# A change to a kernel

A Trainium2 kernel in Tile. Each change is traced through the code before it is run; then its result is given, and at the end why.

## The kernel

This version passes the check below. Parts that the changes do not touch are left out, as marked.

~~~python
from contextlib import ExitStack
import concourse.bass as bass
import concourse.tile as tile
from concourse import mybir
# ... lines 5 to 11 stand in the diff
DRAM = bass.MemoryType.DRAM
# ... lines 13 to 19 stand in the diff
def conv_attn_hybrid(ctx: ExitStack, tc: tile.TileContext, x, w_in, conv_w, conv_b, w_xproj, w_dt, b_dt,
                     a_log, d_param, w_out, w_kv, q_proj, gate_w, gate_b, weight1, weight2, out):
    nc = tc.nc
    NB, C, HH, WW = x.shape
    T = HH * WW
    NBLK = T // L
    NCH = T // P
    DI = w_in.shape[1] // 2
    NH2 = DI // P
    R, N = w_dt.shape[0], a_log.shape[1]
    NX = R + 2 * N
    KC = conv_w.shape[1]
    HD = q_proj.shape[0]
    E = gate_w.shape[0]
    HID = weight1.shape[2]
    NHB = HID // P
    O = weight2.shape[2]
    GC = C // 32
    assert C == P and O == P and NH2 == 2 and T % L == 0 and 2 * E == P and NB % 2 == 0
    x_f = x.rearrange("b c h w -> b c (h w)")
    out_f = out.rearrange("b c h w -> b c (h w)")
    dram = ctx.enter_context(tc.tile_pool(name="dram", bufs=1, space=DRAM))
    t2_d = dram.tile([NB, C, T], F32, name="t2_d")
    g_d = dram.tile([NB // 2, P, T], F32, name="g_d")
    const = ctx.enter_context(tc.tile_pool(name="const", bufs=1))
    ident = const.tile([P, P], F32, name="ident")
    make_identity(nc, ident)
    ones = const.tile([P, P], F32, name="ones")
    nc.gpsimd.memset(ones, 1.0)
    mean_w = const.tile([P, P], F32, name="mean_w")
    nc.gpsimd.memset(mean_w, 1.0 / C)
    eps = const.tile([P, 1], F32, name="eps")
    nc.gpsimd.memset(eps, 1e-5)
    def chunk_mean(ps, src, blk):
        m = ps.tile([P, L], F32, tag="ps", name="mean_ps")
        nc.tensor.matmul(m, mean_w, src[:, bass.ts(blk, L)], start=True, stop=True)
        return m
    def token_rstd(act, ps, acc, pool, src):
        var = acc.tile([P, L], F32, tag="acc", name="var_ps")
        for blk in range(NBLK):
            m = chunk_mean(ps, src, blk)
            cen = pool.tile([P, L], F32, tag="cen", name="cen_s")
            nc.vector.tensor_tensor(cen, src[:, bass.ts(blk, L)], m, ALU.subtract)
            act(cen, cen, AF.Square)
            for c in range(L // P):
                k = blk * (L // P) + c
                nc.tensor.matmul(var[:, k : k + 1], cen[:, bass.ts(c, P)], mean_w[:, 0:1], start=True, stop=True)
        rstd = pool.tile([P, NCH], F32, tag="rstd", name="rstd")
        act(rstd, var[:, :NCH], AF.Sqrt, bias=eps)
        nc.vector.reciprocal(rstd, rstd)
        return rstd
    def layer_norm(ps, pool, dst, src, rstd, blk):
        m = chunk_mean(ps, src, blk)
        nc.vector.tensor_tensor(dst, src[:, bass.ts(blk, L)], m, ALU.subtract)
        diag = pool.tile([P, L // P, P], F32, tag="diag", name="diag")
        for c in range(L // P):
            k = blk * (L // P) + c
            nc.gpsimd.tensor_scalar(diag[:, c, :], ident, rstd[:, k : k + 1], None, ALU.mult)
        r = ps.tile([P, L], F32, tag="ps", name="rstd_ps")
        nc.tensor.matmul(r, ones, diag.rearrange("p c t -> p (c t)"), start=True, stop=True)
        nc.vector.tensor_tensor(dst, dst, r, ALU.mult)
    with ExitStack() as st:
        wp = st.enter_context(tc.tile_pool(name="wp", bufs=1))
# ... lines 83 to 92 stand in the diff
        nc.gpsimd.affine_select(out=gm3, in_=gm3, compare_op=ALU.is_ge, fill=0.0, base=0,
# ... lines 94 to 107 stand in the diff
        wdt = wp.tile([R, DI], F32, name="wdt")
        wo = wp.tile([P, NH2, C], F32, name="wo")
        a_neg = wp.tile([P, NH2, N], F32, name="a_neg")
        cb = wp.tile([P, NH2], F32, name="cb")
        bdt = wp.tile([P, NH2], F32, name="bdt")
# ... lines 113 to 119 stand in the diff
        nc.sync.dma_start(wo, w_out.rearrange("(a p) j -> p a j", p=P))
        nc.sync.dma_start(a_neg, a_log.rearrange("(a p) n -> p a n", p=P))
        with nc.allow_non_contiguous_dma(reason="three small vectors"):
            nc.sync.dma_start(cb, conv_b.rearrange("(a p) -> p a", p=P))
            nc.sync.dma_start(bdt, b_dt.rearrange("(a p) -> p a", p=P))
            nc.sync.dma_start(dpar, d_param.rearrange("(a p) -> p a", p=P))
# ... lines 126 to 131 stand in the diff
            nc.sync.dma_start(cw, conv_w.partition_broadcast(P))
            for k in range(KC):
                nc.vector.tensor_tensor(wc[:, k, :], wxs, cw[:, :, k], ALU.mult)
            qn = prep.tile([HD, P], F32, name="qn")
# ... lines 136 to 144 stand in the diff
                for g in range(HD // 4):
                    tp = ps.tile([P, 4, P], F32, tag="ps", name="kvt_ps")
                    for h in range(4):
# ... lines 148 to 374 stand in the diff
        ps = st.enter_context(tc.tile_pool(name="rps", bufs=4, space=PSUM))
        acc = st.enter_context(tc.tile_pool(name="racc", bufs=1, space=PSUM))
        lps = st.enter_context(tc.tile_pool(name="lps", bufs=1, space=PSUM))
        big = st.enter_context(tc.tile_pool(name="big", bufs=1))
        tp_ = st.enter_context(tc.tile_pool(name="tp", bufs=2))
        rp_ = st.enter_context(tc.tile_pool(name="rp", bufs=2))
        gn = rp_.tile([E, C], F32, name="gn", bufs=1)
        nc.sync.dma_start(gn, gate_w)
        gt_ps = ps.tile([P, L], F32, tag="ps", name="gt_ps")
        nc.tensor.transpose(gt_ps[:, :E], gn, ident[:E, :E])
        gt = rp_.tile([P, E], F32, name="gt", bufs=1)
        nc.vector.tensor_copy(gt, gt_ps[:, :E])
        gb = rp_.tile([P, 1], F32, name="gb", bufs=1)
        for j in range(2):
            nc.sync.dma_start(gb[j * E : (j + 1) * E, :], gate_b.unsqueeze(1))
        for pr in range(NB // 2):
            xn2, rstd = [], []
            for j in range(2):
                t = tp_.tile([P, T], F32, tag=f"t{j}", name=f"t_{pr}_{j}")
                for i in range(4):
                    sl = bass.ts(i, T // 4)
                    nc.sync.dma_start(t[:, sl], t2_d[2 * pr + j, :, sl])
                xn2.append(t)
                rstd.append(token_rstd(nc.scalar.activation, ps, acc, rp_, t))
            lg = big.tile([P, T], F32, tag="lg", name="lg")
            for i in range(NBLK):
                lp = lps.tile([P, L], F32, tag="lp", name="lp")
                for j in range(2):
                    dst = xn2[j][:, bass.ts(i, L)]
                    layer_norm(ps, rp_, dst, xn2[j], rstd[j], i)
                    nc.tensor.matmul(lp[j * E : (j + 1) * E, :], gt, dst, start=True, stop=True)
                nc.scalar.activation(lg[:, bass.ts(i, L)], lp, AF.Identity, bias=gb)
            top = rp_.tile([P, 8], F32, tag="top", name="top")
            nc.vector.max(top, lg)
            neg = rp_.tile([P, 1], F32, tag="neg", name="neg")
            nc.vector.tensor_scalar(neg, top[:, 0:1], -1.0, None, ALU.mult)
            g = big.tile([P, T], F32, tag="g", name="g")
            den = rp_.tile([P, 1], F32, tag="sden", name="sden")
            nc.scalar.activation(g, lg, AF.Exp, bias=neg, accum_out=den)
            nc.vector.reciprocal(den, den)
            rep = big.tile([P, T], F32, tag="rep", name="rep")
            nc.vector.match_replace(out=rep, in_to_replace=top, in_values=lg, imm_value=NEG)
            nc.vector.tensor_tensor(rep, rep, lg, ALU.not_equal)
            nc.vector.scalar_tensor_tensor(g, g, den, rep, ALU.mult, ALU.mult)
            nc.sync.dma_start(g_d[pr], g)
            pl = [acc.tile([P, L], F32, tag=f"pl{j}", name=f"pl{j}") for j in range(2)]
            for k in range(NCH):
                tps = ps.tile([P, 4, P], F32, tag="ps", name="tps")
                for j in range(2):
                    nc.tensor.transpose(tps[:, j, :], xn2[j][:, bass.ts(k, P)], ident)
                nc.tensor.transpose(tps[:, 2, :], g[:, bass.ts(k, P)], ident)
                tt = rp_.tile([P, 3, P], F32, tag="tt", name="tt")
# ... lines 427 to 432 left out
    ot = ff.tile([P, NB, E], F32, name="ot")
    with ExitStack() as st:
        ps = st.enter_context(tc.tile_pool(name="eps", bufs=2, space=PSUM))
        wpool = st.enter_context(tc.tile_pool(name="ew", bufs=2))
        ep = st.enter_context(tc.tile_pool(name="ep", bufs=1))
        hp = st.enter_context(tc.tile_pool(name="hp", bufs=2))
        EG = 4
# ... lines 440 to 445 left out
        for k in range(NHB):
            tp = ps.tile([P, L], F32, tag="ps", name="b1_ps")
            nc.tensor.transpose(tp[:, :E], b1n[:, bass.ts(k, P)], ident[:E, :E])
            nc.vector.tensor_copy(b1t[:, :, k], tp[:, :E])
        tp = ps.tile([P, L], F32, tag="ps", name="b2_ps")
        nc.tensor.transpose(tp[:, :E], b2n, ident[:E, :E])
        nc.vector.tensor_copy(b2t, tp[:, :E])
        for e0 in range(0, E, EG):
# ... lines 454 to 458 left out
            hps = ps.tile([P, EG * NHB, NB], F32, tag="hps", name="hps")
            for e in range(EG):
                for k in range(NHB):
                    nc.tensor.matmul(hps[:, e * NHB + k, :], w1[:, e, bass.ts(k, P)], pooled[:, e0 + e, :],
                                     start=True, stop=True)
            hs = hp.tile([P, EG * NHB, NB], F32, tag="hs", name="hs")
            bias = b1t[:, e0 : e0 + EG, :].rearrange("p e k -> p (e k)").unsqueeze(2)
# ... lines 466 to 474 left out
    with ExitStack() as st:
        ps = st.enter_context(tc.tile_pool(name="cps", bufs=4, space=PSUM))
        cp = st.enter_context(tc.tile_pool(name="cp", bufs=2))
        for pr in range(NB // 2):
            tp = ps.tile([P, L], F32, tag="ps", name="on_ps")
            nc.tensor.transpose(tp[:, :P], ot[:, 2 * pr : 2 * pr + 2, :].rearrange("p b e -> p (b e)"), ident)
            on = cp.tile([P, O], F32, tag="on", name="on")
# ... lines 482 to 484 left out
            for j in range(2):
# ... lines 486 to 488 left out
                rows = slice(j * E, (j + 1) * E)
                for i in range(NBLK):
                    sl = bass.ts(i, L)
                    fp = ps.tile([P, L], F32, tag="ps", name="f_ps")
# ... lines 493 to 498 left out
def kernel(**inputs):
# ... lines 500 to 505 left out
    arrays, args = {}, []
    for name in _INS:
        a = _np.ascontiguousarray(inputs[name])
        arrays[f"in_{name}_dram"] = a
        args.append(nc.dram_tensor(f"in_{name}_dram", a.shape, _mybir.dt.from_np(a.dtype), kind="ExternalInput").ap())
    args.append(nc.dram_tensor("out_0_dram", inputs["x"].shape, _mybir.dt.float32, kind="ExternalOutput").ap())
# ... lines 512 to 515 left out
~~~

## The check

Each version is built for the chip and then run in the instruction-level simulator with its race detector on. The run must end, and the outputs must be finite and agree with the reference within bounds. A version can fail by a data race, a semaphore race, a deadlock, NaN or inf, wrong values, a read of memory that it has not written, or a refusal by the build. The simulator fills memory that was never written with NaN and refuses most reads of bytes that still belong to an earlier tile. Tile gives a tile its slot at its first write; tiles of one tag take their slots in the order in which the code first writes them, while other ready work may be reordered; a deadlock over slots is found when the kernel is built.

## Change 1, to the kernel above

~~~diff
--- before.py
+++ after.py
@@ -5,7 +5,7 @@
 from concourse.masks import make_identity
 from concourse._compat import with_exitstack
 F32 = mybir.dt.float32
-I32 = mybir.dt.int32
+BF16 = mybir.dt.bfloat16
 AF = mybir.ActivationFunctionType
 ALU = mybir.AluOpType
 PSUM = bass.MemoryType.PSUM
@@ -13,7 +13,14 @@
 P = 128
 L = 512
 NEG = -3.0e38
+OFF = -1.0e30
 EXP_LN = "natural_log_exp_and_others"
+class InOrder:
+    def __init__(self, tc, engine):
+        self.tc, self.engine = tc, engine
+    def __getattr__(self, name):
+        f = getattr(self.engine, name)
+        return lambda *args, **kw: self.tc.keep_in_program_order(f(*args, **kw))
 def bc(ap, shape):
     return ap.to_broadcast(list(shape))
 @with_exitstack
@@ -83,10 +90,13 @@
         ps = st.enter_context(tc.tile_pool(name="ps", bufs=3, space=PSUM))
         acc = st.enter_context(tc.tile_pool(name="acc", bufs=1, space=PSUM))
         yps = st.enter_context(tc.tile_pool(name="yps", bufs=1, space=PSUM))
-        aps = st.enter_context(tc.tile_pool(name="aps", bufs=2, space=PSUM))
-        tri = wp.tile([P, P], F32, name="tri")
-        nc.gpsimd.affine_select(out=tri, in_=ones, compare_op=ALU.is_ge, fill=0.0, base=0,
-                                pattern=[[1, P]], channel_multiplier=-1)
+        bps = st.enter_context(tc.tile_pool(name="bps", bufs=1, space=PSUM))
+        PE, DVE, ACT, POOL = (InOrder(tc, e) for e in (nc.tensor, nc.vector, nc.scalar, nc.gpsimd))
+        cmat = wp.tile([P, P], F32, name="cmat")
+        nc.vector.tensor_tensor(cmat, ident, mean_w, ALU.subtract)
+        identb = wp.tile([P, P], BF16, name="identb")
+        nc.vector.tensor_copy(identb, ident)
+        maskb = wp.tile([P, P], BF16, name="maskb")
         gmat = wp.tile([P, P], F32, name="gmat")
         nc.gpsimd.memset(gmat, 1.0 / GC)
         gm3 = gmat.rearrange("p (g j) -> p g j", j=GC)
@@ -94,14 +104,6 @@
                                 pattern=[[-GC, P // GC], [0, GC]], channel_multiplier=1)
         nc.gpsimd.affine_select(out=gm3, in_=gm3, compare_op=ALU.is_ge, fill=0.0, base=GC - 1,
                                 pattern=[[GC, P // GC], [0, GC]], channel_multiplier=-1)
-        sel = wp.tile([P, HD, P], F32, name="sel")
-        nc.gpsimd.memset(sel, 0.0)
-        nc.gpsimd.affine_select(out=sel, in_=sel, compare_op=ALU.not_equal, fill=1.0, base=0,
-                                pattern=[[1, HD], [0, P]], channel_multiplier=-1)
-        onehot = wp.tile([P, HD, HD], F32, name="onehot")
-        nc.gpsimd.memset(onehot, 0.0)
-        nc.gpsimd.affine_select(out=onehot, in_=onehot, compare_op=ALU.not_equal, fill=1.0, base=0,
-                                pattern=[[1, HD], [-1, HD]], channel_multiplier=0)
         wc = wp.tile([P, KC, DI], F32, name="wc")
         wz = wp.tile([P, DI], F32, name="wz")
         wx = wp.tile([P, NH2, NX], F32, name="wx")
@@ -113,7 +115,18 @@
         dpar = wp.tile([P, NH2], F32, name="dpar")
         wk = wp.tile([P, HD, P], F32, name="wk")
         wv = wp.tile([P, HD, P], F32, name="wv")
-        q1 = wp.tile([P, HD, HD], F32, name="q1")
+        q1 = wp.tile([P, 4, 2, 32], F32, name="q1")
+        e1 = wp.tile([P, L // P * 4, 2, 32], F32, name="e1")
+        lh = wp.tile([P, 4, L], F32, name="lh")
+        rh = wp.tile([P, 4, L], F32, name="rh")
+        carry = wp.tile([P, P], F32, name="carry")
+        negc = wp.tile([P, 1], F32, name="negc")
+        nc.vector.memset(negc, NEG)
+        nc.vector.memset(q1, 0.0)
+        nc.vector.memset(e1, 0.0)
+        nc.vector.memset(carry, 0.0)
+        nc.vector.memset(lh, -1.0)
+        nc.vector.memset(rh, 1.0)
         nc.sync.dma_start(wz, w_in[:, DI:])
         nc.sync.dma_start(wx, w_xproj.rearrange("(a p) j -> p a j", p=P))
         nc.sync.dma_start(wdt, w_dt)
@@ -126,6 +139,11 @@
         nc.scalar.activation(a_neg, a_neg, AF.Exp)
         nc.vector.tensor_scalar(a_neg, a_neg, -1.0, None, ALU.mult)
         with tc.tile_pool(name="prep", bufs=1) as prep:
+            mask = prep.tile([P, P], F32, name="mask")
+            nc.gpsimd.memset(mask, 0.0)
+            nc.gpsimd.affine_select(out=mask, in_=mask, compare_op=ALU.is_ge, fill=OFF, base=0,
+                                    pattern=[[1, P]], channel_multiplier=-1)
+            nc.vector.tensor_copy(maskb, mask)
             wxs = prep.tile([P, DI], F32, name="wxs")
             nc.sync.dma_start(wxs, w_in[:, :DI])
             cw = prep.tile([P, DI, KC], F32, name="cw")
@@ -136,9 +154,8 @@
             nc.sync.dma_start(qn, q_proj)
             qt_ps = ps.tile([P, L], F32, tag="ps", name="qt_ps")
             nc.tensor.transpose(qt_ps[:, :HD], qn, ident[:HD, :HD])
-            qt = prep.tile([P, HD], F32, name="qt")
-            nc.vector.tensor_copy(qt, qt_ps[:, :HD])
-            nc.vector.tensor_tensor(q1, onehot, bc(qt.unsqueeze(2), [P, HD, HD]), ALU.mult)
+            for g in range(2):
+                nc.vector.tensor_copy(q1[:, :, g, g], qt_ps[:, 4 * g : 4 * g + 4])
             kvn = prep.tile([P, HD, 2, C], F32, name="kvn")
             nc.sync.dma_start(kvn, w_kv.rearrange("(h d two) c -> d h two c", h=HD, two=2))
             for j, dst in ((0, wk), (1, wv)):
@@ -148,227 +165,429 @@
                         nc.tensor.transpose(tp[:, h, :], kvn[:, 4 * g + h, j, :], ident)
                     nc.vector.tensor_copy(dst[:, bass.ts(g, 4), :], tp)
         xp = st.enter_context(tc.tile_pool(name="xp", bufs=2))
-        up = st.enter_context(tc.tile_pool(name="up", bufs=2))
+        xbp = st.enter_context(tc.tile_pool(name="xbp", bufs=2))
+        xsp = st.enter_context(tc.tile_pool(name="xsp", bufs=1))
         mp = st.enter_context(tc.tile_pool(name="mp", bufs=2))
         m1 = st.enter_context(tc.tile_pool(name="m1", bufs=1))
-        np_ = st.enter_context(tc.tile_pool(name="np", bufs=4))
-        bcp = st.enter_context(tc.tile_pool(name="bcp", bufs=2))
-        at = st.enter_context(tc.tile_pool(name="at", bufs=2))
+        dap = st.enter_context(tc.tile_pool(name="dap", bufs=7))
+        hp_ = st.enter_context(tc.tile_pool(name="hp", bufs=2))
+        bcp = st.enter_context(tc.tile_pool(name="bcp", bufs=3))
+        tmp = st.enter_context(tc.tile_pool(name="tmp", bufs=5))
+        vp_ = st.enter_context(tc.tile_pool(name="vp", bufs=L // P))
         a1 = st.enter_context(tc.tile_pool(name="a1", bufs=1))
         stp = st.enter_context(tc.tile_pool(name="stp", bufs=2))
         bcd = st.enter_context(tc.tile_pool(name="bcd", bufs=3, space=DRAM))
-        def act(*args, **kw):
-            tc.keep_in_program_order(nc.scalar.activation(*args, **kw))
-        rd = a1.tile([P, L], F32, name="rd")
-        carry = a1.tile([P, P], F32, name="carry")
-        nc.vector.memset(rd, 0.0)
-        nc.vector.memset(carry, 0.0)
-        def load(b):
-            u = up.tile([P, KC - 1 + T], F32, tag="u", name=f"u_{b}")
-            nc.gpsimd.memset(u[:, : KC - 1], 0.0)
+        NK = NB * NBLK
+        blocks, gn, res, att = {}, {}, {}, {}
+        def load_exp():
+            tc.keep_in_program_order(nc.scalar.preload_act_table_set(EXP_LN))
+        def softplus(out_, in_, bias):
+            ACT.activation(out_, in_, AF.Softplus, bias=bias)
+        def bank(name):
+            return ps.tile([P, L], F32, tag="ps", name=name)
+        def short(name):
+            return tmp.tile([P, L], F32, tag="tmp", name=name)
+        def gn_load(b, i):
+            if i == 0:
+                gn[b] = dict(stats=stp.tile([P, NBLK, 6], F32, tag="stats", name="stats"))
+            t = xsp.tile([P, L], F32, tag="xs", name="xs")
+            nc.sync.dma_start(t, x_f[b, :, bass.ts(i, L)])
+            gn[b]["t"] = t
+        def gn_stats(b, i):
+            DVE.bn_stats(gn[b]["stats"][:, i, :], gn[b]["t"])
+        def gn_end(b):
+            mv = stp.tile([P, 2], F32, tag="mv", name="mv")
+            DVE.bn_aggr(mv, gn[b]["stats"].rearrange("p a b -> p (a b)"))
+            gp = bank("gn_ps")
+            PE.matmul(gp[:, 0:1], gmat, mv[:, 0:1], start=True, stop=True)
+            gs = stp.tile([P, 4], F32, tag="gs", name="gs")
+            DVE.tensor_copy(gs[:, 0:1], gp[:, 0:1])
+            DVE.tensor_tensor(gs[:, 1:2], mv[:, 0:1], gs[:, 0:1], ALU.subtract)
+            DVE.tensor_tensor(gs[:, 1:2], gs[:, 1:2], gs[:, 1:2], ALU.mult)
+            DVE.tensor_tensor(gs[:, 1:2], gs[:, 1:2], mv[:, 1:2], ALU.add)
+            gp2 = bank("gn_ps2")
+            PE.matmul(gp2[:, 0:1], gmat, gs[:, 1:2], start=True, stop=True)
+            ACT.activation(gs[:, 2:3], gp2[:, 0:1], AF.Ln, bias=eps)
+            ACT.activation(gs[:, 3:4], gs[:, 2:3], AF.Exp, scale=-0.5)
+            gn[b]["gs"] = gs
+        def load_block(k):
+            b, i = divmod(k, NBLK)
+            t = xbp.tile([P, KC - 1 + L], F32, tag="xb", name="xb")
+            if i == 0:
+                POOL.memset(t[:, : KC - 1], 0.0)
+                nc.sync.dma_start(t[:, KC - 1 :], x_f[b, :, :L])
+            else:
+                nc.sync.dma_start(t, x_f[b, :, i * L - (KC - 1) : (i + 1) * L])
+            blocks[k] = dict(k=k, b=b, i=i, xb=t)
+        def norm_block(k):
+            w = blocks[k]
+            t, gs = w["xb"], gn[w["b"]]["gs"]
+            t = t[:, KC - 1 :] if w["i"] == 0 else t
+            POOL.tensor_scalar(t, t, gs[:, 0:1], gs[:, 3:4], ALU.subtract, ALU.mult)
+        def conv(k, a):
+            w = blocks[k]
+            pt = w[f"xs{a}"] = bank("xs_ps")
+            for t in range(KC):
+                PE.matmul(pt, wc[:, t, bass.ts(a, P)], w["xb"][:, t : t + L], start=(t == 0), stop=(t == KC - 1))
+        def conv_silu(k):
+            w = blocks[k]
+            xc = w["xc"] = mp.tile([P, NH2, L], F32, tag="xc", name="xc")
+            for a in range(NH2):
+                ACT.activation(xc[:, a, :], w[f"xs{a}"], AF.Silu, bias=cb[:, a : a + 1])
+        def gate_silu(k):
+            w = blocks[k]
+            z = w["z"] = m1.tile([P, NH2, L], F32, tag="z", name="z")
+            for a in range(NH2):
+                pt = bank("z_ps")
+                PE.matmul(pt, wz[:, bass.ts(a, P)], w["xb"][:, KC - 1 :], start=True, stop=True)
+                ACT.activation(z[:, a, :], pt, AF.Silu)
+        def xproj(k):
+            w = blocks[k]
+            pt = bank("dbl_ps")
+            for a in range(NH2):
+                PE.matmul(pt[:NX, :], wx[:, a, :], w["xc"][:, a, :], start=(a == 0), stop=(a == NH2 - 1))
+            dbl = w["dbl"] = m1.tile([NX, L], F32, tag="dbl", name="dbl")
+            ACT.copy(dbl, pt[:NX, :])
+            bcs = w["bcs"] = bcd.tile([2 * N, L], F32, tag="bcs", name="bcs")
+            nc.sync.dma_start(bcs, dbl[R:, :])
+        def delta(k):
+            w = blocks[k]
+            d = w["delta"] = mp.tile([P, NH2, L], F32, tag="delta", name="delta")
+            for a in range(NH2):
+                pt = bank("dt_ps")
+                PE.matmul(pt, wdt[:, bass.ts(a, P)], w["dbl"][:R, :], start=True, stop=True)
+                softplus(d[:, a, :], pt, bdt[:, a : a + 1])
+        def delta_x(k):
+            w = blocks[k]
+            du = w["du"] = mp.tile([P, NH2, L], F32, tag="du", name="du")
+            POOL.tensor_tensor(du, w["delta"], w["xc"], ALU.mult)
+        def skip(k):
+            xc = blocks[k]["xc"]
+            for a in range(NH2):
+                ACT.activation(xc[:, a, :], xc[:, a, :], AF.Copy, scale=dpar[:, a : a + 1])
+        def load_bc(k, n):
+            w = blocks[k]
+            t = w["bc", n] = bcp.tile([P, 2, L], F32, tag="bc", name="bct")
+            nc.sync.dma_start(t, w["bcs"][n : n + N + 1 : N, :].partition_broadcast(P))
+        def decay(k, n):
+            w = blocks[k]
+            da = w["da", n] = dap.tile([P, NH2, L], F32, tag="da", name="da")
+            for a in range(NH2):
+                ACT.activation(da[:, a, :], w["delta"][:, a, :], AF.Exp, scale=a_neg[:, a, n : n + 1])
+        def scan(k, n):
+            w = blocks[k]
+            b, i = w["b"], w["i"]
+            if n == 0 and i == 0:
+                gn[b]["state"] = stp.tile([P, N, NH2], F32, tag="state", name="state")
+            bt, da = w.pop(("bc", n)), w["da", n]
+            bx = bps.tile([P, NH2, L], F32, tag="bx", name="bx")
+            DVE.tensor_tensor(bx, w["du"], bc(bt[:, 0:1, :], [P, NH2, L]), ALU.mult)
+            h = w["h", n] = hp_.tile([P, NH2, L], F32, tag="h", name="h")
+            for a in range(NH2):
+                DVE.tensor_tensor_scan(h[:, a, :], da[:, a, :], bx[:, a, :],
+                                       0.0 if i == 0 else gn[b]["state"][:, n, a : a + 1], ALU.mult, ALU.add)
+            POOL.tensor_tensor(da, h, bc(bt[:, 1:2, :], [P, NH2, L]), ALU.mult)
+        def keep_state(k, n):
+            w = blocks[k]
+            h = w.pop(("h", n))
+            if w["i"] < NBLK - 1:
+                ACT.copy(gn[w["b"]]["state"][:, n, :], h[:, :, L - 1])
+        def add_y(k, n):
+            w = blocks[k]
+            if n < 0:
+                w["y"] = yps.tile([P, L // P, DI], F32, tag="y", name="y_ps")
+                src = w["xc"]
+            else:
+                src = w.pop(("da", n))
+            for c in range(L // P):
+                for a in range(NH2):
+                    PE.matmul(w["y"][:, c, bass.ts(a, P)], src[:, a, bass.ts(c, P)], ident,
+                              start=(n < 0 and c % 2 == 0 and a == 0), stop=(n == N - 1),
+                              is_transpose=True, skip_group_check=True)
+        def take_y(k):
+            w = blocks[k]
+            yt = w["yt"] = m1.tile([P, L // P, DI], F32, tag="yt", name="yt")
+            for c in range(0, L // P, 2):
+                ACT.copy(yt[:, c : c + 2, :], w["y"][:, c : c + 2, :])
+        def turn_y(k):
+            w = blocks[k]
+            for a in range(NH2):
+                yb = w[f"yb{a}"] = bank("yb_ps")
+                for c in range(L // P):
+                    PE.transpose(yb[:, bass.ts(c, P)], w["yt"][:, c, bass.ts(a, P)], ident)
+        def gate(k):
+            w = blocks[k]
+            for a in range(NH2):
+                DVE.tensor_tensor(w["z"][:, a, :], w[f"yb{a}"], w["z"][:, a, :], ALU.mult)
+        def out_proj(k):
+            w = blocks[k]
+            w["o"] = bank("o_ps")
+            for a in range(NH2):
+                PE.matmul(w["o"], wo[:, a, :], w["z"][:, a, :], start=(a == 0), stop=(a == NH2 - 1))
+        def load_residual(b):
+            res[b] = xp.tile([P, T], F32, tag="xt", name="xt")
+            nc.sync.dma_start(res[b], x_f[b])
+        def residual(k):
+            w = blocks.pop(k)
+            o = short("o")
+            ACT.copy(o, w["o"])
+            J = L // HH
+            xv = res[w["b"]].rearrange("p (i j) -> p j i", j=WW)[:, w["i"] * J : (w["i"] + 1) * J, :]
+            POOL.tensor_tensor(xv, xv, o.rearrange("p (j i) -> p j i", j=J), ALU.add)
+        def where(m):
+            b, i = divmod(m, NBLK)
+            return b, i, res[b][:, bass.ts(i, L)]
+        def ln_center(m):
+            b, i, xs = where(m)
+            s = att[m] = dict(cen=bank("cen_ps"))
+            PE.matmul(s["cen"], cmat, xs, start=True, stop=True)
+            s["sq"] = short("sq")
+            ACT.activation(s["sq"], s["cen"], AF.Square)
+        def ln_scale(m):
+            s = att[m]
+            var = bank("var_ps")
+            PE.matmul(var, mean_w, s.pop("sq"), start=True, stop=True)
+            s["rstd"] = short("rstd")
+            ACT.activation(s["rstd"], var, AF.Ln, bias=eps)
+            ACT.activation(s["rstd"], s["rstd"], AF.Exp, scale=-0.5)
+        def ln_apply(m):
+            s = att[m]
+            s["xn"] = a1.tile([P, L], F32, tag="xn", name="xn", bufs=2)
+            DVE.tensor_tensor(s["xn"], s.pop("cen"), s.pop("rstd"), ALU.mult)
+        def key(m, h):
+            s = att[m]
+            kp = bank("k_ps")
+            PE.matmul(kp, wk[:, h, :], s["xn"], start=True, stop=True)
+            s["kt", h] = short("kt")
+            ACT.activation(s["kt", h], kp, AF.Silu)
+        def score(m, g):
+            s = att[m]
+            if g == 0:
+                s["s"] = acc.tile([P, L], F32, tag="acc", name="s_ps")
             for j in range(4):
-                nc.sync.dma_start(u[:, KC - 1 + j * (T // 4) : KC - 1 + (j + 1) * (T // 4)],
-                                  x_f[b, :, bass.ts(j, T // 4)])
-            stats = stp.tile([P, NBLK, 6], F32, tag="stats", name="stats")
-            for i in range(NBLK):
-                nc.vector.bn_stats(stats[:, i, :], u[:, KC - 1 + i * L : KC - 1 + (i + 1) * L])
-            mv = stp.tile([P, 2], F32, tag="mv", name="mv")
-            nc.vector.bn_aggr(mv, stats.rearrange("p a b -> p (a b)"))
-            gp = ps.tile([P, L], F32, tag="ps", name="gn_ps")
-            nc.tensor.matmul(gp[:, 0:1], gmat, mv[:, 0:1], start=True, stop=True)
-            gs = stp.tile([P, 4], F32, tag="gs", name="gs")
-            nc.vector.tensor_copy(gs[:, 0:1], gp[:, 0:1])
-            nc.vector.tensor_tensor(gs[:, 1:2], mv[:, 0:1], gs[:, 0:1], ALU.subtract)
-            nc.vector.tensor_tensor(gs[:, 1:2], gs[:, 1:2], gs[:, 1:2], ALU.mult)
-            nc.vector.tensor_tensor(gs[:, 1:2], gs[:, 1:2], mv[:, 1:2], ALU.add)
-            gp2 = ps.tile([P, L], F32, tag="ps", name="gn_ps2")
-            nc.tensor.matmul(gp2[:, 0:1], gmat, gs[:, 1:2], start=True, stop=True)
-            nc.vector.tensor_copy(gs[:, 2:3], gp2[:, 0:1])
-            state = stp.tile([P, N, NH2], F32, tag="state", name="state")
-            return dict(b=b, u=u, gs=gs, state=state)
-        def group_norm(s):
-            u, gs = s["u"], s["gs"]
-            act(gs[:, 2:3], gs[:, 2:3], AF.Sqrt, bias=eps)
-            nc.vector.reciprocal(gs[:, 3:4], gs[:, 2:3])
-            for i in range(NBLK):
-                ui = u[:, KC - 1 + i * L : KC - 1 + (i + 1) * L]
-                nc.vector.tensor_scalar(ui, ui, gs[:, 0:1], gs[:, 3:4], ALU.subtract, ALU.mult)
-        def load_residual(s):
-            s["x"] = xp.tile([P, T], F32, tag="xt", name="xt")
-            nc.gpsimd.dma_start(s["x"], x_f[s["b"]])
-        def ssm_conv(s, i):
-            u = s["u"]
-            xc = mp.tile([P, NH2, L], F32, tag="xc", name="xc")
-            for a in range(NH2):
-                pt = ps.tile([P, L], F32, tag="ps", name="xs_ps")
-                for k in range(KC):
-                    nc.tensor.matmul(pt, wc[:, k, bass.ts(a, P)], u[:, i * L + k : i * L + k + L],
-                                     start=(k == 0), stop=(k == KC - 1))
-                act(xc[:, a, :], pt, AF.Silu, bias=cb[:, a : a + 1])
-            dbl_ps = ps.tile([P, L], F32, tag="ps", name="dbl_ps")
-            for a in range(NH2):
-                nc.tensor.matmul(dbl_ps[:NX, :], wx[:, a, :], xc[:, a, :], start=(a == 0), stop=(a == NH2 - 1))
-            dbl = m1.tile([NX, L], F32, tag="dbl", name="dbl")
-            nc.vector.tensor_copy(dbl, dbl_ps[:NX, :])
-            bcs = bcd.tile([2 * N, L], F32, tag="bcs", name="bcs")
-            nc.sync.dma_start(bcs, dbl[R:, :])
-            return dict(s=s, i=i, xc=xc, dbl=dbl, bcs=bcs)
-        def ssm_delta(w):
-            delta = mp.tile([P, NH2, L], F32, tag="delta", name="delta")
-            du = mp.tile([P, NH2, L], F32, tag="du", name="du")
-            w["delta"], w["du"] = delta, du
-            for a in range(NH2):
-                pt = ps.tile([P, L], F32, tag="ps", name="dt_ps")
-                nc.tensor.matmul(pt, wdt[:, bass.ts(a, P)], w["dbl"][:R, :], start=True, stop=True)
-                act(delta[:, a, :], pt, AF.Softplus, bias=bdt[:, a : a + 1])
-            nc.vector.tensor_tensor(du, delta, w["xc"], ALU.mult)
-        def ssm_scan(w, n):
-            i, state = w["i"], w["s"]["state"]
-            if n == 0:
-                w["y"] = yps.tile([P, NH2, L], F32, tag="y", name="y_ps")
-            if n % 2 == 0:
-                w["bt"] = bcp.tile([P, 2, L], F32, tag="bt", name="bt")
-                nc.sync.dma_start(w["bt"], w["bcs"][n : n + 2, :].partition_broadcast(P))
-                w["ct"] = bcp.tile([P, 2, L], F32, tag="ct", name="ct")
-                nc.sync.dma_start(w["ct"], w["bcs"][N + n : N + n + 2, :].partition_broadcast(P))
-            one = slice(n % 2, n % 2 + 1)
-            h = np_.tile([P, NH2, L], F32, tag="h", name="h")
-            nc.vector.tensor_tensor(h, w["du"], bc(w["bt"][:, one, :], [P, NH2, L]), ALU.mult)
-            for a in range(NH2):
-                da = aps.tile([P, L], F32, tag="da", name="da")
-                act(da, w["delta"][:, a, :], AF.Exp, scale=a_neg[:, a, n : n + 1])
-                nc.vector.tensor_tensor_scan(h[:, a, :], da, h[:, a, :],
-                                             0.0 if i == 0 else state[:, n, a : a + 1], ALU.mult, ALU.add)
-            if i < NBLK - 1:
-                nc.gpsimd.tensor_copy(state[:, n, :], h[:, :, L - 1])
-            nc.gpsimd.tensor_tensor(h, h, bc(w["ct"][:, one, :], [P, NH2, L]), ALU.mult)
-            for a in range(NH2):
-                nc.tensor.matmul(w["y"][:, a, :], ident, h[:, a, :], start=(n == 0), stop=(n == N - 1))
-        def ssm_out(w):
-            i, s = w["i"], w["s"]
-            y = m1.tile([P, NH2, L], F32, tag="yo", name="y")
-            for a in range(NH2):
-                pt = ps.tile([P, L], F32, tag="ps", name="z_ps")
-                nc.tensor.matmul(pt, wz[:, bass.ts(a, P)], s["u"][:, KC - 1 + i * L : KC - 1 + (i + 1) * L],
-                                 start=True, stop=True)
-                z = m1.tile([P, L], F32, tag="z", name="z")
-                act(z, pt, AF.Silu)
-                ya = y[:, a, :]
-                nc.vector.scalar_tensor_tensor(ya, w["xc"][:, a, :], dpar[:, a : a + 1], w["y"][:, a, :],
-                                               ALU.mult, ALU.add)
-                nc.vector.tensor_tensor(ya, ya, z, ALU.mult)
-            o_ps = ps.tile([P, L], F32, tag="ps", name="o_ps")
-            for a in range(NH2):
-                nc.tensor.matmul(o_ps, wo[:, a, :], y[:, a, :], start=(a == 0), stop=(a == NH2 - 1))
-            J = L // HH
-            xv = s["x"].rearrange("p (i j) -> p j i", j=WW)[:, i * J : (i + 1) * J, :]
-            nc.vector.tensor_tensor(xv, xv, o_ps.rearrange("p (j i) -> p j i", j=J), ALU.add)
-        def attn_silu(s, i):
+                PE.matmul(s["s"][32 * j : 32 * j + 32, :], q1[:, j, g, :], s.pop(("kt", 4 * g + j)),
+                          start=(g == 0), stop=(g == 1))
+        def score_max(m):
+            b, i = divmod(m, NBLK)
+            s = att[m]
             if i == 0:
-                s["rstd"] = token_rstd(act, ps, acc, at, s["x"])
-            xn = at.tile([P, L], F32, tag="xn", name="xn")
-            layer_norm(ps, at, xn, s["x"], s["rstd"], i)
-            s_ps = acc.tile([P, L], F32, tag="acc", name="s_ps")
+                gn[b]["mx"] = stp.tile([P, 1], F32, tag="mx0", name="mx0")
+                gn[b]["den"] = stp.tile([P, 1], F32, tag="den0", name="den0")
+            s["le"] = a1.tile([P, L], F32, tag="le", name="le")
+            ACT.copy(s["le"], s["s"])
+            mx = s["mx"] = a1.tile([P, L], F32, tag="mx", name="mx")
+            DVE.tensor_tensor_scan(mx, bc(negc, [P, L]), s["s"], NEG if i == 0 else gn[b]["mx"], ALU.max, ALU.max)
+            DVE.tensor_copy(gn[b]["mx"], mx[:, L - 1 : L])
+            POOL.tensor_tensor(s["le"], s["le"], mx, ALU.subtract)
+            for u in range(2):
+                for q in range(2):
+                    r = 64 * u + 32 * q
+                    nc.sync.dma_start(lh[64 * u : 64 * u + 1, 2 * q : 2 * q + 2, :], s["le"][r : r + 2, :])
+        def score_exp(m):
+            s = att[m]
+            s["e"] = a1.tile([P, L], F32, tag="e", name="e")
+            ACT.activation(s["e"], s.pop("le"), AF.Exp)
+        def score_sum(m):
+            b, i = divmod(m, NBLK)
+            s = att[m]
+            DVE.tensor_tensor_scan(s["mx"], bc(ones[:, 0:1], [P, L]), s["e"], 0.0 if i == 0 else gn[b]["den"],
+                                   ALU.mult, ALU.add)
+            DVE.tensor_copy(gn[b]["den"], s["mx"][:, L - 1 : L])
+            et = bank("et_ps")
+            for c in range(L // P):
+                PE.transpose(et[:, bass.ts(c, P)], s["e"][:, bass.ts(c, P)], ident)
+            etv = et.rearrange("p (n q) -> p n q", q=32)[:, :, 0:2]
+            ACT.copy(e1.rearrange("p n g q -> p n (g q)")[:, :, 0::33], etv)
+        def score_log(m):
+            s = att[m]
+            ACT.activation(s["mx"], s["mx"], AF.Ln)
+            for u in range(2):
+                for q in range(2):
+                    r = 64 * u + 32 * q
+                    nc.sync.dma_start(rh[64 * u + 1 : 64 * u + 2, 2 * q : 2 * q + 2, :], s["mx"][r : r + 2, :])
+            ACT.activation(s["e"], s.pop("mx"), AF.Exp, scale=-1.0)
+        def value(m, c, g):
+            s = att[m]
+            if g == 0:
+                s["v", c] = vp_.tile([P, HD, P], F32, tag="v", name="v")
+            hs = bass.ts(g, 4)
+            vp = ps.tile([P, 4, P], F32, tag="ps", name="v_ps")
+            PE.matmul(vp.rearrange("p h d -> p (h d)"), s["xn"][:, bass.ts(c, P)],
+                      wv[:, hs, :].rearrange("p h d -> p (h d)"), start=True, stop=True)
+            ACT.activation(s["v", c][:, hs, :], vp, AF.Silu)
+        def weights(m, c):
+            s = att[m]
+            wm = s["wm", c] = a1.tile([P, 2, 2, 2, P], F32, tag="wm", name="wm", bufs=2)
+            for u in range(2):
+                rows = slice(64 * u, 64 * u + 2)
+                rp = bank("w_ps")
+                PE.matmul(rp, identb, bc(maskb.unsqueeze(1), [P, 4, P]), start=True, stop=True)
+                for x in range(4):
+                    PE.matmul(rp[:, bass.ts(x, P)], lh[rows, x, bass.ts(c, P)], rh[rows, x, bass.ts(c, P)],
+                              start=False, stop=True, skip_group_check=True)
+                ACT.activation(wm[:, u].rearrange("p q g t -> p (q g t)"), rp, AF.Exp)
+        def attend(m, c):
+            b, i = divmod(m, NBLK)
+            s = att[m]
+            if c == 0:
+                s["o"] = acc.tile([P, L], F32, tag="acc", name="ao_ps")
+            first, last = i == 0 and c == 0, i == NBLK - 1 and c == L // P - 1
+            cols, v, wm = bass.ts(c, P), s.pop(("v", c)), s.pop(("wm", c))
             for h in range(HD):
-                kp = ps.tile([P, L], F32, tag="ps", name="k_ps")
-                nc.tensor.matmul(kp, wk[:, h, :], xn, start=True, stop=True)
-                kt = at.tile([P, L], F32, tag="kt", name="kt")
-                act(kt, kp, AF.Silu)
-                nc.tensor.matmul(s_ps[:HD, :], q1[:, h, :], kt, start=(h == 0), stop=(h == HD - 1))
-            s["sc"] = a1.tile([HD, L], F32, tag="sc", name="sc")
-            nc.vector.tensor_copy(s["sc"], s_ps[:HD, :])
-            s["v"] = []
-            for c in range(L // P):
-                v = at.tile([P, HD, P], F32, tag="v", name="v", bufs=L // P)
-                for g in range(HD // 4):
-                    hs = bass.ts(g, 4)
-                    vp = ps.tile([P, 4, P], F32, tag="ps", name="v_ps")
-                    nc.tensor.matmul(vp.rearrange("p h d -> p (h d)"), xn[:, bass.ts(c, P)],
-                                     wv[:, hs, :].rearrange("p h d -> p (h d)"), start=True, stop=True)
-                    act(v[:, hs, :], vp, AF.Silu)
-                s["v"].append(v)
-        def attn_weights(s, i):
-            if i == 0:
-                s["mx"] = stp.tile([HD, 1], F32, tag="mx0", name="mx0")
-                s["den"] = stp.tile([HD, 1], F32, tag="den0", name="den0")
-            sc = s["sc"]
-            mx = a1.tile([HD, L], F32, tag="mx", name="mx")
-            nc.vector.tensor_tensor_scan(mx, sc, sc, NEG if i == 0 else s["mx"], ALU.max, ALU.max)
-            nc.vector.tensor_copy(s["mx"], mx[:, L - 1 : L])
-            nc.vector.tensor_tensor(sc, sc, mx, ALU.subtract)
-            act(sc, sc, AF.Exp)
-            nc.vector.tensor_tensor_scan(mx, bc(ones[:HD, 0:1], [HD, L]), sc, 0.0 if i == 0 else s["den"],
-                                         ALU.mult, ALU.add)
-            nc.vector.tensor_copy(s["den"], mx[:, L - 1 : L])
-            nc.vector.reciprocal(rd[:HD, :], mx)
-            et_ps = ps.tile([P, L], F32, tag="ps", name="et_ps")
-            for c in range(L // P):
-                nc.tensor.transpose(et_ps[:, bass.ts(c, HD)], sc[:, bass.ts(c, P)], ident[:HD, :HD])
-            s["et"] = a1.tile([P, L // P, HD], F32, tag="et", name="et")
-            nc.vector.tensor_copy(s["et"].rearrange("p c h -> p (c h)"), et_ps[:, : L // P * HD])
-        def attn_out(s, i):
-            o_ps = acc.tile([P, L], F32, tag="acc", name="ao_ps")
-            for c in range(L // P):
-                cols = bass.ts(c, P)
-                v = s["v"][c]
-                wm = at.tile([P, HD, P], F32, tag="wm", name="wm")
-                for g in range(HD // 4):
-                    hs = bass.ts(g, 4)
-                    rp = ps.tile([P, 4, P], F32, tag="ps", name="r_ps")
-                    for h in range(4):
-                        nc.tensor.matmul(rp[:, h, :], sel[:, 4 * g + h, :], rd[:, cols], start=True, stop=True)
-                    nc.vector.tensor_tensor(wm[:, hs, :], rp, bc(tri.unsqueeze(1), [P, 4, P]), ALU.mult)
-                nc.gpsimd.tensor_tensor(v, v, bc(s["et"][:, c, :].unsqueeze(2), [P, HD, P]), ALU.mult)
-                first = i == 0 and c == 0
-                last = i == NBLK - 1 and c == L // P - 1
-                if not first:
-                    nc.tensor.matmul(o_ps[:, cols], carry, rd[:, cols], start=True, stop=False)
-                for h in range(HD):
-                    nc.tensor.matmul(o_ps[:, cols], v[:, h, :], wm[:, h, :], start=(first and h == 0),
-                                     stop=(h == HD - 1))
-                if not last:
-                    cp = ps.tile([P, L], F32, tag="ps", name="carry_ps")
-                    for h in range(HD):
-                        nc.tensor.matmul(cp[:HD, :P], onehot[:, h, :], v[:, h, :], start=(h == 0), stop=(h == HD - 1))
-                    if first:
-                        nc.vector.tensor_copy(carry[:HD, :], cp[:HD, :P])
-                    else:
-                        nc.vector.tensor_tensor(carry[:HD, :], carry[:HD, :], cp[:HD, :P], ALU.add)
-            xs = s["x"][:, bass.ts(i, L)]
-            nc.vector.scalar_tensor_tensor(xs, o_ps, 1.0 / HD, xs, ALU.mult, ALU.add)
-            nc.gpsimd.dma_start(t2_d[s["b"], :, bass.ts(i, L)], xs)
-        batches = [load(0)]
-        group_norm(batches[0])
-        blocks = {0: ssm_conv(batches[0], 0)}
-        for step in range((NB + 1) * NBLK):
-            b, i = divmod(step, NBLK)
-            if i == NBLK // 2 and b + 1 < NB:
-                batches.append(load(b + 1))
-            if i == NBLK - 2 and b + 1 < NB:
-                group_norm(batches[b + 1])
-            done, cur, nxt = blocks.pop(step - 1, None), blocks.get(step), None
-            if done is not None:
-                ssm_out(done)
-            if step + 1 < NB * NBLK:
-                nxt = blocks[step + 1] = ssm_conv(batches[(step + 1) // NBLK], (step + 1) % NBLK)
-            before = batches[b - 1] if 1 <= b <= NB else None
-            if before is not None:
-                attn_silu(before, i)
-            if step == 0:
-                ssm_delta(cur)
-            if nxt is not None:
-                ssm_delta(nxt)
-            tc.keep_in_program_order(nc.scalar.preload_act_table_set(EXP_LN))
+                g, j = divmod(h, 4)
+                PE.matmul(s["o"][:, cols], v[:, h, :], wm[:, j // 2, j % 2, g, :], start=(h == 0),
+                          stop=(first and h == HD - 1))
+            if not first:
+                PE.matmul(s["o"][:, cols], carry, s["e"][:, cols], start=False, stop=True)
+            if not last:
+                cp = bank("carry_ps")
+                for g in range(2):
+                    for j in range(4):
+                        PE.matmul(cp[32 * j : 32 * j + 32, :P], e1[:, 4 * c + j, g, :], v[:, 4 * g + j, :],
+                                  start=(g == 0), stop=(g == 1))
+                if first:
+                    DVE.tensor_copy(carry, cp[:, :P])
+                else:
+                    DVE.tensor_tensor(carry, carry, cp[:, :P], ALU.add)
+        def finish(m):
+            b, i, xs = where(m)
+            s = att.pop(m)
+            DVE.scalar_tensor_tensor(xs, s["o"], 1.0 / HD, xs, ALU.mult, ALU.add)
+            nc.sync.dma_start(t2_d[b, :, bass.ts(i, L)], xs)
+        LAG = NBLK + 1
+        order = [(k, n) for k in range(NK) for n in range(N)]
+        made = 0
+        def decays(k, n, count):
+            nonlocal made
+            for _ in range(count):
+                if made < len(order) and made <= k * N + n + 5 and order[made][0] in blocks \
+                        and "delta" in blocks[order[made][0]]:
+                    decay(*order[made])
+                    made += 1
+        for i in range(NBLK):
+            gn_load(0, i)
+            gn_stats(0, i)
+        gn_load(1, 0)
+        gn_stats(1, 0)
+        load_exp()
+        gn_end(0)
+        load_block(0)
+        norm_block(0)
+        conv(0, 0)
+        conv(0, 1)
+        conv_silu(0)
+        xproj(0)
+        delta(0)
+        delta_x(0)
+        skip(0)
+        load_exp()
+        for n in range(3):
+            load_bc(0, n)
+        decays(0, 0, 5)
+        for k in range(NK + LAG):
+            b, i = divmod(k, NBLK)
+            cur = k if k < NK else None
+            prev = k - 1 if 0 <= k - 1 < NK else None
+            nxt = k + 1 if k + 1 < NK else None
+            m = k - LAG if k >= LAG else None
+            mn = k - LAG + 1 if 0 <= k - LAG + 1 < NK else None
+            stat = divmod(k + 1 + NBLK, NBLK)
+            stat = stat if stat[0] < NB else None
             for n in range(N):
-                if n == 2:
-                    if before is not None:
-                        attn_weights(before, i)
                 if cur is not None:
-                    ssm_scan(cur, n)
-            if before is not None:
-                attn_out(before, i)
-            if cur is not None and i == 0:
-                load_residual(cur["s"])
+                    scan(cur, n)
+                    later = k * N + n + 3
+                    if later < NK * N and order[later][0] in blocks and "bcs" in blocks[order[later][0]]:
+                        load_bc(*order[later])
+                    if n:
+                        keep_state(cur, n - 1)
+                if prev is not None and n == 0:
+                    keep_state(prev, N - 1)
+                if n < 3 and m is not None:
+                    for h in ((0, 1), (2, 3, 4), (5, 6, 7))[n]:
+                        key(m, h)
+                    if n:
+                        score(m, n - 1)
+                if prev is not None and n < 2:
+                    add_y(prev, N - 2 + n)
+                    if n == 1:
+                        take_y(prev)
+                if prev is not None and n == 2:
+                    turn_y(prev)
+                if cur is not None and n >= 2:
+                    if n == 2:
+                        add_y(cur, -1)
+                    add_y(cur, n - 2)
+                if n == 3:
+                    load_exp()
+                    if m is not None:
+                        score_max(m)
+                    if prev is not None:
+                        gate(prev)
+                        out_proj(prev)
+                if 3 <= n <= 6:
+                    decays(k, n, 2)
+                if n == 4:
+                    if prev is not None:
+                        residual(prev)
+                    if m is not None:
+                        score_exp(m)
+                    if nxt is not None:
+                        conv(nxt, 0)
+                if n == 5:
+                    if m is not None:
+                        score_sum(m)
+                    if nxt is not None:
+                        conv(nxt, 1)
+                if n == 6 and m is not None:
+                    score_log(m)
+                if n == 7:
+                    if nxt is not None:
+                        conv_silu(nxt)
+                    if cur is not None:
+                        gate_silu(cur)
+                    if nxt is not None:
+                        xproj(nxt)
+                if 7 <= n <= 9 and m is not None:
+                    for x in ((0, 1), (2, 3, 4), (5, 6, 7))[n - 7]:
+                        value(m, x // 2, x % 2)
+                if n == 9:
+                    if nxt is not None:
+                        delta(nxt)
+                if n == 10:
+                    load_exp()
+                    if nxt is not None:
+                        delta_x(nxt)
+                if n >= 10:
+                    decays(k, n, 2)
+                    if m is not None and n < 14:
+                        weights(m, n - 10)
+                    if m is not None and 10 < n < 15:
+                        attend(m, n - 11)
+                if n == 13 and mn is not None:
+                    ln_center(mn)
+                if n == 14:
+                    if mn is not None:
+                        ln_scale(mn)
+                    if nxt is not None:
+                        skip(nxt)
+                if n == 15:
+                    if mn is not None:
+                        ln_apply(mn)
+                    if m is not None:
+                        finish(m)
+                if n == 0 and k + 1 < NK:
+                    load_block(k + 1)
+                if n == 2 and k + 1 < NK:
+                    norm_block(k + 1)
+                if n == 0 and i == 1 and cur is not None:
+                    load_residual(b)
+                if n == 8 and stat is not None:
+                    gn_load(*stat)
+                if n == 12 and stat is not None:
+                    gn_stats(*stat)
+                if n == 14 and stat is not None and stat[1] == NBLK - 1:
+                    gn_end(stat[0])
     ff = ctx.enter_context(tc.tile_pool(name="ff", bufs=1))
     pooled = ff.tile([P, E, NB], F32, name="pooled")
     with ExitStack() as st:
~~~

### Trace

1. The hunks in order.
   - `I32` becomes `BF16`; `OFF` and the `InOrder` wrapper are added.
   - The PSUM pool `aps` becomes `bps`. `tri`, `sel` and `onehot` go; `cmat`, `identb` and `maskb` come.
   - `q1` is reshaped to [P,4,2,32]. `e1`, `lh`, `rh`, `carry` and `negc` are new, each with a memset.
   - `prep` builds the mask and the diagonal `q1`.
   - The main loop is rewritten: halo blocks `xb`, group norm by Ln/Exp, `y` accumulated by transposes, and attention weights as exp of (score − log den) in PSUM.
   - SBUF pools are re-cut: `dap` 7, `hp` 2, `bcp` 3, `tmp` 5, `vp` 4.

2. PSUM banks. `ps` takes 3 and `acc` 1. `y` is [P,4,256] fp32, 4 KiB, so 2 banks; `bx` is [P,2,512] fp32, also 2. The total is 8 of 8.

3. SBUF. T is not printed. With T=4096, KC=4, R=8, N=16, HD=8, per partition: const 1568, wp 39488, xp 32768, xbp 4160, xsp 2048, mp 24576, m1 10240, dap 28672, hp 8192, bcp 12288, tmp 10240, vp 16384, a1 18432, stp 896. The sum is 209952 against about 208 KiB, so about 3 KB remains. Smaller T only helps; a larger T would already have strained the old `up` plus `xp`. `prep` closes before these pools open.

4. Does the `dap` ring starve? `decays(0,0,5)` makes 0..4. At n=3, 4, 5 and 6 `made` becomes 7, 9, 11 and 12, the last stopped by `made <= k*N+n+5`. At n=10 and 11 it reaches 16. At n=12, `order[16]` is (1,0), whose `delta` was made at n=9. The highest tile allowed is kN+n+5, which takes the slot of kN+n−2. `add_y(cur, n - 2)` stands above the decays in the same trip, so the release is always emitted first. Scan 20 in block 1 finds da 20 made at k=0, n=15.

5. `bcp`: `later = k*N+n+3` is loaded after `scan(cur, n)`, whose tile is then finished. At n=13 it needs `bcs` of block k+1, written by `xproj(nxt)` at n=7. `w["bcs"][n : n + N + 1 : N, :]` picks rows n and n+N; at n=15 the end is 32, in range.

6. `ps` with 3 slots. At n=2 `turn_y` holds yb0 and yb1 after all keys; `out_proj` at n=3 takes the third after `gate` reads both. At n=4 xs0, n=5 et and xs1; `conv_silu` frees xs0 and xs1 at n=7. Could `cen` starve `gn_end` at n=14? `cen` lives from n=13 to n=15, leaving two slots. `carry_ps` and `var` have their readers emitted before `gn_ps`. Slots come from a free pool, so gn_ps takes one of those two. A strict rotation would have put it on `cen`, but allocation is not described so.

7. `tmp` with 5: kt0..kt4 fill it by n=1. `score(m, 0)` pops 0..3 before keys 5..7 at n=2. `sq` and `rstd` are consumed by n=15, `o` by `residual` at n=4. `acc`: `s` is read at n=3, `ao_ps` begins at n=11 and is read in `finish` at n=15, and the next `s` begins later. `hp_`: h(n+2) follows `keep_state(n)`, emitted in trip n+1. Nothing waits on a later-emitted instruction.

8. Lag. The last `residual` of a batch is at k=(b+1)·NBLK, n=4; the first `ln_center` of that batch is at the same k, n=13. `load_residual` is at i=1, n=0, before the first `residual` at n=4. The third `xt` is loaded at k=(b+2)·NBLK+1, after `finish` at (b+2)·NBLK, n=15. The residual tile is complete when read.

9. `add_y`. `start` is set only for n<0, c even, a=0: once per bank, since two c of 256 fill 512 columns. The Trainium skill's PSUM page says a first matmul clears the bank's bits and later writes overwrite where clear and add where set. Does a transpose add? That page denies it for 1- and 2-byte elements only, and says an fp32 transpose sets the bit. All operands are fp32, so accumulation is the consistent reading, though not stated outright. `skip(nxt)` scales `xc` at n=14, after `xproj` (n=7) and `delta_x` (n=10) read it.

10. Scores. Head 4g+j sits in row 32j+g because `q1[:, :, g, g]` holds columns 4g..4g+3. The four j write different quadrants; each `start` at g=0 clears only its own. Other rows are 0: running max 0, exp 1, sum a positive count, Ln and reciprocal finite. `e1` index `0::33` hits (0,0) and (1,1), and etv index 4c+j matches its use. Unused carry rows remain 0, so 0 times finite adds nothing.

11. Weights. `lh` row 64u holds le and row 64u+1 holds −1; `rh` row 64u holds 1 and row 64u+1 holds log den. The K=2 product is le(s) − log den(t), with the mask −1e30 for s>t. den is at least 1, so Ln is safe. Each u has its own bank. The mask matmul opens it with `start=True` over 512 columns, so the four products add. Could row tiles collide in a bank? For u=1 the products use rows 64–65 while the mask matmul spans all 128 rows. They share array rows rather than being disjoint tiles, and Tile keeps queue order. This remains a mild risk.

12. The DMA `lh[64 * u : 64 * u + 1, 2 * q : 2 * q + 2, :]` from `s["le"][r : r + 2, :]` pairs [1,2,512] with [2,512]. Byte counts and order agree, and each side takes its partitions from dim 0. Whether the builder wants equal ranks is not stated.

13. Engines. GpSimd operands (`du`, `da`, `le`, `xb`, `xv` with `o`) are all SBUF; `residual` evacuates through `ACT.copy`. VectorE instructions have at most one PSUM input: scan with `bx`, `gate` with `yb`, `ln_apply` with `cen`. The bf16 tiles enter only a matmul into fp32 PSUM and hold 0, 1 and −1e30.

14. Unwritten reads. `state[:, n]` is written by `keep_state` in the previous block; block 0 uses 0.0. For i=0 the halo is memset to zero and excluded from the norm. `carry` at a new batch is copied, not added. `gs` of the next batch comes at i=NBLK−2, before `norm_block` at i=NBLK−1. Some readers of removed names could lie in left-out lines; none shows in print.

15. No fault follows from the printed lines. The riskiest new access is the accumulating fp32 transpose into `y`, opened by one `start` per bank in `start=(n < 0 and c % 2 == 0 and a == 0)`. Next are the unequal-rank DMA and the thin SBUF margin. The forecast is that it will pass.

Verdict before the run: it passes the check (chance of passing: 75 in 100).

### Result

The version passed the check. It also gave the right result on a Trainium2 chip.

## Why change 1 passed

A near version deadlocked:

~~~text
DeadlockException: Deadlock detected!
Tile xt_8350 (needed by I-8351, InstDMACopy from kernel.py::329) is waiting for a slot of tag 'xt' (without tag= or offset=, a tile's tag is its name) of pool 'xp' (bufs=2); all of that tag's slots are held by xt_329, xt_3473.
Tile xb_8977 (needed by I-8978, InstDMACopy from kernel.py::220) is waiting for a slot of tag 'xb' (without tag= or offset=, a tile's tag is its name) of pool 'xbp' (bufs=2); all of that tag's slots are held by xb_7724, xb_8348.
[cut]
~~~

From that version to this one (the hunks that bear on the fault; 5 others are left out):

~~~diff
--- before.py
+++ after.py
@@ -327,5 +327,5 @@
         def load_residual(b):
             res[b] = xp.tile([P, T], F32, tag="xt", name="xt")
-            nc.gpsimd.dma_start(res[b], x_f[b])
+            nc.sync.dma_start(res[b], x_f[b])
         def residual(k):
             w = blocks.pop(k)
@@ -452,5 +454,5 @@
             s = att.pop(m)
             DVE.scalar_tensor_tensor(xs, s["o"], 1.0 / HD, xs, ALU.mult, ALU.add)
-            nc.gpsimd.dma_start(t2_d[b, :, bass.ts(i, L)], xs)
+            nc.sync.dma_start(t2_d[b, :, bass.ts(i, L)], xs)
         LAG = NBLK + 1
         order = [(k, n) for k in range(NK) for n in range(N)]
@@ -579,5 +581,5 @@
                 if n == 2 and k + 1 < NK:
                     norm_block(k + 1)
-                if n == 0 and i == 0 and cur is not None:
+                if n == 0 and i == 1 and cur is not None:
                     load_residual(b)
                 if n == 8 and stat is not None:
~~~

The tightest spot is `load_residual` against `finish`. `xp` has two `xt` slots, and a batch keeps its slot until its last `finish`. For batch 0 that is m = NBLK−1, so with `LAG = NBLK + 1` it falls at k = 2·NBLK, n = 15.

The passing line `if n == 0 and i == 1 and cur is not None:` asks for batch 2's `xt` at k = 2·NBLK+1, n = 0, after that `finish` in program order. The first `residual` of batch 2 comes later, in the same k at n = 4.

The near version had `i == 0`: it asked at k = 2·NBLK, n = 0, before the `finish` that frees a slot. Its message shows this: xt_8350 waits while xt_329 and xt_3473 hold both slots. The load and the `t2_d` store in `finish` were both on `nc.gpsimd`, as are the ordered POOL products that `add_y` needs. Likely the waiting load held these back, so block 2·NBLK never let go of its `xb`, and xb_8977 waits too. The rest of the message is cut, so the cycle's other edges are not shown. None of the three changed lines was run alone.

The rule comes from the code and message: a slot's last reader must not be held back, by data or by an engine's kept program order, behind the request that needs the slot.

The trace in hindsight. The forecast was right. Step 8 decided it: the third `xt` load at (b+2)·NBLK+1 follows the `finish` at (b+2)·NBLK, n = 15; recounted, both hold. Step 4's limit of kN+n+5 against seven slots, step 7's five `kt` tiles and step 3's 209952 bytes also recount.

Step 1 is false in calling `carry` new: the old code had it in `a1` with the same memset, and the change moves it to `wp`.

Step 14 is false in "`state[:, n]` is written by `keep_state` in the previous block": for n = 15 the write is `keep_state(prev, N - 1)`, in the current block's n = 0 trip, still before scan 15.

Step 3 rests on shapes not printed. Step 7's closing claim did not try `wm`; its two slots suffice, since `attend` 0 at n = 11 precedes `weights` 2 at n = 12.

The result settles the doubts on accumulating transposes and unequal DMA ranks, for simulator and chip alike. On row tiles in one bank it shows only that no collision spoiled these runs.

To carry over. When a pipelined load takes a slot from a small ring, compute the trip of the old holder's last reader from the lag, and check that the request is emitted after it, above all where both are issued on one engine.
